# A change to a kernel

A Trainium2 kernel in raw Bass. Each change is traced through the code before it is run; then its result is given, and at the end why.

## The inputs

The reference program's inputs, by name, type and shape:

~~~text
x: float32 [1, 256, 512]
ctx_512: float32 [1, 4096, 128]
L0_xattn_Wq: float32 [2048, 512]
L0_xattn_w_kc_q: float32 [16, 128, 384]
L0_xattn_w_kc_kv: float32 [16, 128, 128]
L0_xattn_W_qr: float32 [16, 384, 64]
L0_xattn_W_kr: float32 [16, 128, 64]
L0_xattn_Wo: float32 [512, 2048]
L0_attn_Wqa: float32 [512, 128]
L0_attn_Wqb: float32 [128, 1536]
L0_attn_Wkva: float32 [512, 192]
L0_attn_Wkvb: float32 [128, 1024]
L0_attn_Wo: float32 [512, 512]
L0_ffn_router_w: float32 [32, 512]
L0_ffn_e_bias: float32 [32]
L0_ffn_W_gate: float32 [32, 512, 256]
L0_ffn_W_up: float32 [32, 512, 256]
L0_ffn_W_down: float32 [32, 256, 512]
L0_ffn_shared_gate: float32 [512, 512]
L0_ffn_shared_up: float32 [512, 512]
L0_ffn_shared_down: float32 [512, 512]
~~~

## The kernel

This version passes the check below. Parts that the changes do not touch are left out, as marked.

~~~python
from contextlib import ExitStack
import numpy as np
import concourse.bass as bass
from concourse import mybir
F32 = mybir.dt.float32
BF16 = mybir.dt.bfloat16
ACT = mybir.ActivationFunctionType
ALU = mybir.AluOpType
AX = mybir.AxisListType
P = 128
T = 256
TT = T // P
D = 512
DC = D // P
L = 4096
LT = L // P
H = 16
NPAIR = H // 2
K = 128
CQ = 384
R = 64
GROUP = 4
SLOTS = 2 * LT // GROUP
HALF = SLOTS // 2
VW = 2 * K + 1
NH2 = 16
PE2, NOPE = 64, 32
QW = PE2 + NOPE
V2 = 32
E = 32
FI = 256
FC = FI // P
CAP = 10
SLOT = 32
GE = P // SLOT
NG = E // GE
W_GU = DC * 2 * FI
W_EXP = W_GU + FC * D
RING = 11
RING_LOW = 8
QK_BUFS, SM_BUFS = 4, 5
SH_EARLY = 2
XPW = E * CAP + SLOT - CAP
ROUTE_GROUPS, TOP_GROUPS, TOP_EXPERTS, ROUTE_SCALE = 8, 3, 4, 2.5
NEG = -3.0e38
EPS = 1e-5
C_ID, C_MASK, C_EARLY, C_ONES, C_IOTA, C_COS, C_SIN = 0, 128, 512, 640, 768, 784, 1040
C_END = 1296
W_PAIR = DC * 2 * K + (CQ // P) * 2 * K + (CQ // P) * 2 * R
# ... lines 50 to 64 left out
PLAN, AUX = aux_plan()
LAST_KEY = max(n for s in PLAN for n, step in s if step[0] == "k")
LAST_MAX = max(n for s in PLAN for n, step in s if step[0] == "m")
# ... lines 68 to 84 left out
ROPE_AFTER, PER_ROPE = 18, 8
BEFORE = before_loop()
PAIR_BUFS = 6
def wait(eng, sem, value):
    if isinstance(value, int) and value <= 0:
        return
    eng.wait_ge(sem, value)
def wait_apart(eng, sem, value, passed):
    if not isinstance(value, int):
        eng.wait_ge(sem, value)
        eng.sem_inc(passed, 1)
    else:
        wait(eng, sem, value)
def layer(nc, a, out, stage=3):
    with ExitStack() as ctx:
        def sb(name, shape, dt=F32):
            return ctx.enter_context(nc.sbuf_tensor(name, shape, dt))
        def ps(name, cols):
            return ctx.enter_context(nc.psum_tensor(name, [P, cols], F32))
        def sem(name):
            return ctx.enter_context(nc.semaphore(name))
        top = [0]
        arena = sb("arena", [P, 53100])
        def cut(cols, at=None):
            o = top[0] if at is None else at
            if at is None:
                top[0] += cols
            return arena[:, o:o + cols]
        vx = cut(LT * VW // 2).bitcast(BF16).rearrange("p (t w) -> p t w", w=VW)
        kt_hi = cut(L // 2).bitcast(BF16)
        kt_lo = cut(L // 2).bitcast(BF16)
        stage_at = top[0]
# ... lines 117 to 125 left out
        q_at = top[0]
# ... lines 127 to 134 left out
        xnT = cut(DC * T).rearrange("p (c s) -> p c s", c=DC)
        const = cut(C_END)
        w_at = top[0]
# ... lines 138 to 148 left out
        negm = cut(2).bitcast(BF16)
        rsum = cut(2)
        ctx_in = arena[:, k1_at:k1_at + L].rearrange("p (t d) -> p t d", t=LT)
        rope = arena[:, k2_at:k2_at + L].rearrange("p (t c i) -> p t c i", t=LT, c=2)
        kr = arena[:, stage_at:stage_at + 2048].rearrange("p (b t d) -> p b t d", b=2, t=8)
        kr2 = arena[:, stage_at + 2048:stage_at + 4096].rearrange("p (b t d) -> p b t d", b=2, t=8)
        w_pair = arena[:, r_at:r_at + PAIR_BUFS * W_PAIR].rearrange("p (b n) -> p b n", b=PAIR_BUFS)
        wkr_in = arena[:, r_at + PAIR_BUFS * W_PAIR:r_at + PAIR_BUFS * W_PAIR + H * R]
        b_dup = arena[:, r_at + 14080:r_at + 14336].rearrange("p (b n) -> p b n", b=2)
        ctxT = arena[:, q_at + 3072:q_at + 3584].rearrange("p (b n) -> p b n", b=2)
        latT = arena[:, q_at + 3584:q_at + 4096].rearrange("p (b n) -> p b n", b=2)
        w_qb = arena[:, q_at:q_at + 2048].rearrange("p (h w) -> p h w", h=NH2)
        w_kvb = arena[:, q_at + 2048:q_at + 3072]
        w_kb = w_kvb[:, 0:512].rearrange("p (h w) -> p h w", h=NH2)
        w_vb = w_kvb[:, 512:1024]
        qa = arena[:, q_at + 3072:q_at + 3328]
        ckv = arena[:, q_at + 3328:q_at + 3584]
        rope_b = arena[:, q_at + 3584:q_at + 4096].rearrange("p (b n) -> p b n", b=2)
        wa_at = top[0]
        w_a = cut(DC * (P + P + 3 * V2))
        w_qa = w_a[:, 0:512].rearrange("p (c n) -> p c n", c=DC)
        w_kva = w_a[:, 512:1024].rearrange("p (c n) -> p c n", c=DC)
        w_kpe = w_a[:, 1024:1408].rearrange("p (c n) -> p c n", c=DC)
        qhk = arena[:, top[0]:top[0] + 2 * T].rearrange("p (b n) -> p b n", b=2)
        raw = arena[:, top[0]:top[0] + TT * VW].rearrange("p (s w) -> p s w", s=TT)
        wo2 = cut(DC * D).rearrange("p (c n) -> p c n", c=DC)
        high_at = r_at + (RING - RING_LOW) * W_EXP
        qk = arena[:, high_at:high_at + QK_BUFS * 2 * T].rearrange("p (h n) -> p h n", h=QK_BUFS)
        sm = arena[:, high_at + QK_BUFS * 2 * T:high_at + QK_BUFS * 2 * T + SM_BUFS * 3 * P].rearrange("p (h n) -> p h n", h=SM_BUFS)
        pT = arena[:, w_at:w_at + 768].rearrange("p (b n) -> p b n", b=2)
        v2 = arena[:, w_at + 768:w_at + 1792].rearrange("p (s n) -> p s n", s=TT)
        negm2 = arena[:, w_at + 1792:w_at + 1824].rearrange("p (h s) -> p h s", h=NH2)
        sums2 = arena[:, w_at + 1824:w_at + 1856].rearrange("p (s h) -> p s h", h=NH2)
        rsum2 = arena[:, w_at + 1856:w_at + 1888].rearrange("p (s h) -> p s h", h=NH2)
        ring = [arena[:, o:o + W_EXP] for o in [W_EXP * e for e in range(RING_LOW)]
                + [r_at + W_EXP * e for e in range(RING - RING_LOW)]]
        w_router = cut(DC * E).rearrange("p (c e) -> p c e", c=DC)
        bias_e = cut(E)
        sg = arena[:, high_at:high_at + 2048].rearrange("p (c n) -> p c n", c=DC)
# ... lines 188 to 198 left out
        ident = const[:, C_ID:C_ID + P]
        psS = [ps(f"psS{i}", 1024) for i in range(2)]
        psO = [ps(f"psO{i}", 512) for i in range(2)]
        psA = [ps(f"psA{i}", 512) for i in range(2)]
        psE = [psS[0][:, 0:512], psS[0][:, 512:1024]]
        psF = [psS[1][:, 0:512], psS[1][:, 512:1024]]
# ... lines 205 to 220 left out
        qmax_copied = sem("qmax_copied")
        ctx_sum, ctx_done = sem("ctx_sum"), sem("ctx_done")
        ct_mm, ct_copied, lat_mm, lat_copied, o1_mm, x1_done = (
            sem(n) for n in ("ct_mm", "ct_copied", "lat_mm", "lat_copied", "o1_mm", "x1_done"))
        stored = sem("stored")
        ld_wa, ld_wo2, ld_qb, ld_kvb, ld_router, ld_bias = (
            sem(n) for n in ("ld_wa", "ld_wo2", "ld_qb", "ld_kvb", "ld_router", "ld_bias"))
        qa_mm, qa_copied, kpe_mm, kpe_done, kpe_spread, qk_copied, v_mm, v_copied = (
            sem(n) for n in ("qa_mm", "qa_copied", "kpe_mm", "kpe_done", "kpe_spread", "qk_copied", "v_mm", "v_copied"))
        q2_mm, q2_done, s2_mm, s2_max, s2_exp, pT_mm, pT_copied, o2_mm, o2_done, o2T_mm, o2T_copied, x2_mm, x2_done = (
            sem(n) for n in ("q2_mm", "q2_done", "s2_mm", "s2_max", "s2_exp", "pT_mm", "pT_copied", "o2_mm", "o2_done",
                             "o2T_mm", "o2T_copied", "x2_mm", "x2_done"))
        ld_shared = [sem(f"ld_shared{i}") for i in range(3)]
        ld_gu = [sem(f"ld_gu{i}") for i in range(RING)]
        ld_down = [sem(f"ld_down{i}") for i in range(RING)]
        cleared, logit_mm, sig_exp, sel_done, pos_mm, oh_done, ow_done, xp_mm, xp_copied, owT_mm, owT_copied = (
            sem(n) for n in ("cleared", "logit_mm", "sig_exp", "sel_done", "pos_mm", "oh_done", "ow_done", "xp_mm",
                             "xp_copied", "owT_mm", "owT_copied"))
        sh_mm, sh_silu, sh_done, gu_mm, gu_silu, hid_done, hT_mm, hT_copied, y_mm, y_copied, comb_mm, x3_done = (
# ... lines 240 to 244 left out
        def _(sp):
# ... lines 246 to 257 left out
            def copy_keys(q):
                for j in range(2):
                    src = slice(R * j, R * j + R)
                    wait_apart(sp, s_free, q * AUX + LAST_KEY + 1, sp_passed)
                    wait_apart(sp, s_scores, (q - 1) * SLOTS + HALF * (j + 1), sp_passed)
                    sp.dma_start(k1[0:R, j, :], k_hi[src, :]).then_inc(k_copied[j], 16)
                    sp.dma_start(k1[R:2 * R, j, :], k_lo[src, :]).then_inc(k_copied[j], 16)
                    sp.dma_start(k2[0:R, j, :], k_hi[src, :]).then_inc(k_copied[j], 16)
                    sp.dma_start(q1[:, j, :], q1_all[:, bass.ds(q * 2 + j, 1), :].rearrange("p a s -> p (a s)")).then_inc(k_copied[j], 16)
                    sp.dma_start(q2[0:R, j, :], q2_all[0:R, bass.ds(q * 2 + j, 1), :].rearrange("p a s -> p (a s)")).then_inc(k_copied[j], 16)
# ... lines 268 to 271 left out
            sp.wait_ge(qlo_done, H)
            sp.dma_start(w_a, a["w_a"]).then_inc(ld_wa, 16)
            sp.dma_start(w_router, a["w_router"]).then_inc(ld_router, 16)
            sp.dma_start(bias_e, a["e_bias"].partition_broadcast(P)).then_inc(ld_bias, 16)
# ... lines 276 to 279 left out
            sp.wait_ge(s_pv, NPAIR * SLOTS)
            sp.dma_start(w_qb, a["w_qb"]).then_inc(ld_qb, 16)
            sp.dma_start(w_kvb, a["w_kvb"]).then_inc(ld_kvb, 16)
            sp.wait_ge(ctx_done, H)
            sp.dma_start(wo2, a["w_o2"]).then_inc(ld_wo2, 16)
            def load_expert(e, part, done):
                sp.dma_start(ring[e % RING][:, part], a["w_exp"][e][:, part]).then_inc(done[e % RING], 16)
            gate_up, down = slice(0, W_GU), slice(W_GU, W_EXP)
            for e in range(RING):
# ... lines 289 to 291 left out
                load_expert(e, down, ld_down)
            sp.wait_ge(pT_mm, NH2)
            for i, w in enumerate((sg, su)):
                sp.dma_start(w, a["w_shared"][i]).then_inc(ld_shared[i], 16)
# ... lines 296 to 309 left out
        def _(pool):
            for n in range(4):
                if n == 0:
                    pool.wait_ge(ld_ctx, 16)
                    pool.wait_ge(ld_rope, 16)
                wait(pool, kr_done, n - 1)
                t = slice(8 * n, 8 * n + 8)
                for half in range(2):
# ... lines 318 to 320 left out
                    nc.gpsimd.tensor_tensor(kr2[:, n % 2, :, o].rearrange("p t (i e) -> p t i e", e=2),
                                            ctx_in[:, t, i].rearrange("p t (i e) -> p t i e", e=2),
                                            sin, ALU.mult).then_inc(rot_done, 1)
            def bring(q):
                wait_apart(pool, s_aux, (q - 1) * AUX + LAST_MAX + 1, pool_passed)
                h = q * 2
                nc.gpsimd.tensor_copy(q_max, q1_all[:, bass.ds(h, 2), :]).then_inc(qmax_copied, 1)
                nc.gpsimd.tensor_copy(wkr_now[:, 0, :], wkr_hi[:, bass.ds(q * P, P)]).then_inc(qmax_copied, 1)
                nc.gpsimd.tensor_copy(wkr_now[:, 1, :], wkr_lo[:, bass.ds(q * P, P)]).then_inc(qmax_copied, 1)
            pool.wait_ge(qhi_done, 2)
            pool.wait_ge(wkr_split, 2)
            bring(0)
            pool.wait_ge(kr_done, 4)
            pool.wait_ge(qmax_copied, 3)
            one2 = float(np.array([0x3F803F80], np.uint32).view(np.float32)[0])
            nc.gpsimd.memset(arena[R:R + 1, k2_at:k2_at + L], one2).then_inc(ones_done, 1)
            pool.wait_ge(ones_done, 1)
            def normalise(h):
                o = ctx_all[:, :, bass.ds(h, 1), :].rearrange("p s a d -> p (s a) d")
                wait_apart(pool, s_rsum, h + 1, pool_passed)
                nc.gpsimd.tensor_tensor(o, raw[:, :, 0:K], raw[:, :, K + 1:VW], ALU.add).then_inc(ctx_sum, 1)
                wait_apart(pool, ctx_sum, h + 1, pool_passed)
                nc.gpsimd.tensor_tensor(o, o, rsum.unsqueeze(2).to_broadcast([P, TT, K]), ALU.mult).then_inc(ctx_done, 1)
            pool.wait_ge(qhi_done, H)
            bring(1)
            normalise(0)
            with pool.Fori(2, NPAIR) as q:
                bring(q)
                normalise(q * 2 - 3)
                normalise(q * 2 - 2)
            for h in range(H - 3, H):
                normalise(h)
            pool.wait_ge(q2_mm, NH2)
            nc.gpsimd.memset(arena[:, q_at:q_at + 2048], 0.0).then_inc(cleared, 1)
            pool.wait_ge(x2_mm, 1)
            nc.gpsimd.memset(xpT[:, :, E * CAP:XPW], 0.0).then_inc(cleared, 1)
        @block.scalar
        def _(act):
            def std(n):
                act.wait_ge(ln_var, n)
                nc.scalar.activation(mv.rearrange("p (s c) -> p s c", c=4)[:, 0:TT, 2], mv.rearrange("p (s c) -> p s c", c=4)[:, 0:TT, 1], ACT.Sqrt).then_inc(ln_std, 1)
                for s in range(TT):
                    act.wait_ge(ln_tr, TT * (n - 1) + s + 1)
                    nc.scalar.copy(xnT[:, :, P * s:P * s + P], psE[s].rearrange("p (c s) -> p c s", c=DC)).then_inc(ln_T, 1)
            std(1)
            def rope_high(n):
                act.wait_ge(kr_done, n + 1)
                nc.scalar.copy(vx[:, 8 * n:8 * n + 8, 0:K], kr[:, n % 2]).then_inc(vhi_done, 1)
                act.wait_ge(krT_done, n + 1)
                nc.scalar.copy(kt_hi[:, 1024 * n:1024 * n + 1024], psS[0][:, :]).then_inc(kthi_done, 1)
                if n == 0:
                    act.wait_ge(ld_wkr, 16)
                    nc.scalar.copy(wkr_hi, wkr_in).then_inc(wkr_split, 1)
            def query(what, h):
                if what == "hk":
                    act.wait_ge(qhk_mm, h + 1)
                    wait(act, q_mm, h - 1)
                    nc.scalar.copy(qhk[:, h % 2, :], psO[h % 2][:, 0:T]).then_inc(qhk_copied, 1)
                elif what == "b":
                    act.wait_ge(b_mm, h + 1)
                    nc.scalar.copy(b_dup[:, h % 2, :].rearrange("p (a r) -> p a r", a=2),
                                   psF[h % 2][:, 0:R].unsqueeze(1).to_broadcast([P, 2, R])).then_inc(b_copied, 1)
                else:
                    act.wait_ge(q_mm, h + 1)
                    nc.scalar.copy(q1_all[:, h, :], psF[h % 2][:, T:2 * T]).then_inc(qhi_done, 1)
            def aux(q, n, step):
                if step[0] == "k":
                    act.wait_ge(s_aux, q * AUX + n + 1)
                    wait(act, k_copied[0], q * 80)
                    wait(act, k_copied[1], q * 80)
                    nc.scalar.copy(k_hi[:, 512 * step[1]:512 * step[1] + 512], psA[n % 2][:, :]).then_inc(s_khi, 1)
                elif step[0] == "t":
                    act.wait_ge(s_aux, q * AUX + n + 1)
                    nc.scalar.copy(q2[R:R + 1, step[1], :], psA[n % 2][R:R + 1, 0:T]).then_inc(s_free, 1)
            def head_out(p, j):
                hd = p * 2 + j
                act.wait_ge(s_pv, hd * HALF + HALF)
                wait(act, ctx_done, hd)
                for st in range(TT):
                    nc.scalar.copy(raw[:, st, :], psO[st][:, 0:VW]).then_inc(s_out, 1)
            def body(p, ahead=True):
                for s in range(SLOTS):
                    t = p * SLOTS + s
# ... lines 404 to 427 left out
            for h in range(H):
                act.wait_ge(ct_mm, h + 1)
                wait(act, lat_mm, h - 1)
                nc.scalar.copy(ctxT[:, h % 2, :], psS[0][:, 512 * (h % 2):512 * (h % 2) + T]).then_inc(ct_copied, 1)
            std(2)
            act.wait_ge(qa_mm, 1)
            nc.scalar.copy(qa, psA[0][:, 0:T]).then_inc(qa_copied, 1)
            act.wait_ge(qa_mm, 2)
            nc.scalar.copy(ckv, psA[1][:, 0:T]).then_inc(qa_copied, 1)
            def nope_part(h):
                act.wait_ge(q2_mm, h + 1)
                wait(act, s2_mm, h - QK_BUFS + 1)
                nc.scalar.copy(qk[PE2:QW, h % QK_BUFS, :], psE[h % 2][PE2:QW, :]).then_inc(qk_copied, 1)
                if h == 0:
                    for st in range(TT):
                        act.wait_ge(v_mm, st + 1)
                        nc.scalar.copy(v2[:, st, :], psA[st][:, :]).then_inc(v_copied, 1)
            def exps(h):
                m = sm[:, h % SM_BUFS, :]
                act.wait_ge(s2_max, h + 1)
                nc.scalar.activation(m[:, 0:P], m[:, 0:P], ACT.Exp, bias=negm2[:, h, 0:1],
                                     accum_out=sums2[:, 0, h:h + 1]).then_inc(s2_exp, 1)
                nc.scalar.activation(m[:, P:3 * P], m[:, P:3 * P], ACT.Exp, bias=negm2[:, h, 1:2],
                                     accum_out=sums2[:, 1, h:h + 1]).then_inc(s2_exp, 1)
            def weights_back(h):
                act.wait_ge(pT_mm, h + 1)
                wait(act, o2_mm, h - 1)
                nc.scalar.copy(pT[:, h % 2, :], psA[h % 2][:, 0:3 * P]).then_inc(pT_copied, 1)
            act.wait_ge(kpe_done, 1)
            nc.scalar.copy(qk[0:PE2, 1:QK_BUFS, T:2 * T], qk[0:PE2, 0:1, T:2 * T].to_broadcast([PE2, QK_BUFS - 1, T])).then_inc(kpe_spread, 1)
            for i in range(NH2 + 3):
                if i < NH2:
                    nope_part(i)
                if i >= 3:
                    weights_back(i - 3)
                if 0 <= i - 1 < NH2:
                    exps(i - 1)
            act.wait_ge(o2T_mm, 1)
            nc.scalar.copy(xnT.rearrange("p c s -> p (c s)"), psS[0][:, :]).then_inc(o2T_copied, 1)
            std(3)
            def group_silu(g):
                act.wait_ge(gu_mm, g + 1)
                wait(act, hT_mm, g - 1)
                nc.scalar.activation(hid[:, g % 2, :], psF[g % 2][:, 0:FI], ACT.Silu).then_inc(gu_silu, 1)
            def group_back(g):
                act.wait_ge(hT_mm, g + 1)
                wait(act, y_mm, g - 1)
                nc.scalar.copy(hT[:, g % 2].rearrange("p c n -> p (c n)"), psE[g % 2][:, 0:FI]).then_inc(hT_copied, 1)
            def weights_by_slot():
                for i in range(NG // 2):
                    act.wait_ge(owT_mm, i + 1)
                    nc.scalar.copy(owT[:, 2 * i:2 * i + 2, :].rearrange("p g t -> p (g t)"), psA[i % 2][:, :]).then_inc(owT_copied, 1)
            act.wait_ge(logit_mm, 1)
            nc.scalar.activation(small[0], psA[0][:, 0:TT * E], ACT.Exp, scale=-1.0).then_inc(sig_exp, 1)
            for i in range(DC):
                if i == SH_EARLY:
                    for c in range(DC):
                        act.wait_ge(xp_mm, c + 1)
                        nc.scalar.copy(xpT[:, c, 0:E * CAP], psE[c % 2][:, 0:E * CAP]).then_inc(xp_copied, 1)
                    group_silu(0)
                    weights_by_slot()
# ... lines 489 to 495 left out
        def _(dve):
            def low_query(h):
                dve.wait_ge(qhi_done, h + 1)
                nc.vector.tensor_tensor(q2_all[0:R, h, :], psF[h % 2][0:R, T:2 * T], q1_all[0:R, h, :], ALU.subtract).then_inc(qlo_done, 1)
            steps = [0]
            def link(ins):
                steps[0] += 1
                ins.then_inc(dve_step, 1)
                dve.wait_ge(dve_step, steps[0])
            def layernorm(n):
                st = bn[:, 0:12].rearrange("p (s c) -> p s c", c=6)
                m = mv.rearrange("p (s c) -> p s c", c=4)
                for s in range(TT):
                    link(nc.vector.bn_stats(st[:, s, :], x[:, s, :]))
                for s in range(TT):
                    link(nc.vector.bn_aggr(m[:, s, 0:2], st[:, s, :]))
                nc.vector.tensor_scalar_add(m[:, 0:TT, 1], m[:, 0:TT, 1], EPS).then_inc(ln_var, 1)
                dve.wait_ge(ln_std, n)
                link(nc.vector.reciprocal(m[:, 0:TT, 3], m[:, 0:TT, 2]))
                for s in range(TT):
                    nc.vector.tensor_scalar(xn[:, s, :], x[:, s, :], m[:, s, 0:1], m[:, s, 3:4],
                                            ALU.subtract, ALU.mult).then_inc(ln_xn, 1)
            dve.wait_ge(ld_const, 16)
            nc.vector.tensor_copy(ident_b, ident).then_inc(ident_done, 1)
            link(nc.vector.memset(vx[:, :, K:K + 1], 1.0))
            dve.wait_ge(ld_x, 16)
            layernorm(1)
            def rope_rows(n):
                t = slice(8 * n, 8 * n + 8)
                if n == 0:
                    dve.wait_ge(ld_ctx, 16)
                    dve.wait_ge(ld_rope, 16)
                wait(dve, vhi_done, n - 1)
                wait(dve, krT_done, n - 1)
                link(nc.vector.tensor_tensor(kr[:, n % 2].rearrange("p t (i e) -> p t i e", e=2),
                                             ctx_in[:, t, :].rearrange("p t (i e) -> p t i e", e=2),
                                             rope[:, t, 0, :].unsqueeze(3).to_broadcast([P, 8, 64, 2]), ALU.mult))
                dve.wait_ge(rot_done, 2 * n + 2)
                nc.vector.tensor_tensor(kr[:, n % 2], kr[:, n % 2], kr2[:, n % 2], ALU.add).then_inc(kr_done, 1)
            def rope_low(n):
                t = slice(8 * n, 8 * n + 8)
                dve.wait_ge(vhi_done, n + 1)
                nc.vector.tensor_tensor(vx[:, t, K + 1:VW], kr[:, n % 2], vx[:, t, 0:K], ALU.subtract).then_inc(vlo_done, 1)
                dve.wait_ge(vlo_done, n + 1)
                dve.wait_ge(kthi_done, n + 1)
                nc.vector.tensor_tensor(kt_lo[:, 1024 * n:1024 * n + 1024], psS[0][:, :],
                                        kt_hi[:, 1024 * n:1024 * n + 1024], ALU.subtract).then_inc(ktlo_done, 1)
                if n == 0:
                    dve.wait_ge(wkr_split, 1)
                    nc.vector.tensor_tensor(wkr_lo, wkr_in, wkr_hi, ALU.subtract).then_inc(wkr_split, 1)
            def aux(q, n, step):
# ... lines 547 to 549 left out
                if step[0] == "k":
                    c = slice(512 * step[1], 512 * step[1] + 512)
                    dve.wait_ge(s_khi, q * 8 + step[1] + 1)
                    nc.vector.tensor_tensor(k_lo[:, c], psA[n % 2][:, :], k_hi[:, c], ALU.subtract).then_inc(s_free, 1)
                elif step[0] == "m":
                    _, c, j, st = step
                    nc.vector.reduce_max(maxes[:, TT * j + st, c:c + 1], psA[n % 2][:, :], AX.X).then_inc(s_free, 1)
                if n == LAST_MAX:
                    dve.wait_ge(s_free, q * AUX + n + 1)
# ... lines 559 to 561 left out
            def one_over_sum(p, j):
                hd = p * 2 + j
                dve.wait_ge(s_out, hd * 2 + 2)
                wait(dve, ctx_done, hd)
                nc.vector.reciprocal(rsum, raw[:, :, K]).then_inc(s_rsum, 1)
            def body(p, ahead=True):
                for s in range(SLOTS):
                    t = p * SLOTS + s
# ... lines 570 to 595 left out
            for h in range(H):
                dve.wait_ge(lat_mm, h + 1)
                wait(dve, o1_mm, h - 1)
                nc.vector.tensor_copy(latT[:, h % 2, :], psA[h % 2][:, 0:T]).then_inc(lat_copied, 1)
            dve.wait_ge(o1_mm, H)
            for st in range(TT):
                ins = nc.vector.tensor_tensor(x[:, st, :], psO[st][:, :], x[:, st, :], ALU.add)
            ins.then_inc(x1_done, 1)
            dve.wait_ge(x1_done, 1)
            layernorm(2)
            cos2, sin2 = const[:, C_COS:C_COS + T], const[:, C_SIN:C_SIN + T]
            def roped(out_ap, bank, b):
                link(nc.vector.tensor_tensor(out_ap, bank[0:PE2, 0:T], cos2[0:PE2, :], ALU.mult))
                link(nc.vector.tensor_tensor(rope_b[0:PE2, b, :], bank[0:PE2, T:2 * T], sin2[0:PE2, :], ALU.mult))
                return nc.vector.tensor_tensor(out_ap, out_ap, rope_b[0:PE2, b, :], ALU.add)
            dve.wait_ge(kpe_mm, 1)
            roped(qk[0:PE2, 0, T:2 * T], psO[0], 0).then_inc(kpe_done, 1)
            dve.wait_ge(kpe_done, 1)
            scale = float(np.float32(1.0) / np.sqrt(np.float32(QW)))
            for h in range(NH2 + 1):
                if h < NH2:
                    dve.wait_ge(q2_mm, h + 1)
                    wait(dve, s2_mm, h - QK_BUFS + 1)
                    roped(qk[0:PE2, h % QK_BUFS, 0:T], psE[h % 2], h % 2).then_inc(q2_done, 1)
                if h:
                    g = h - 1
                    m = sm[:, g % SM_BUFS, :]
                    dve.wait_ge(s2_mm, h)
                    wait(dve, pT_mm, g - SM_BUFS + 1)
                    link(nc.vector.scalar_tensor_tensor(m, psF[g % 2][:, 0:3 * P], scale, const[:, C_MASK:C_MASK + 3 * P], ALU.mult, ALU.add))
                    nc.vector.tensor_reduce(negm2[:, g, 0:1], m[:, 0:P], AX.X, ALU.max, negate=True)
                    nc.vector.tensor_reduce(negm2[:, g, 1:2], m[:, P:3 * P], AX.X, ALU.max, negate=True).then_inc(s2_max, 1)
            dve.wait_ge(s2_exp, 2 * NH2)
            link(nc.vector.reciprocal(rsum2.rearrange("p s h -> p (s h)"), sums2.rearrange("p s h -> p (s h)")))
            dve.wait_ge(o2_mm, NH2)
            for st in range(TT):
                nc.vector.tensor_tensor(xn[:, st, :].rearrange("p (h v) -> p h v", h=NH2), psO[st][:, :].rearrange("p (h v) -> p h v", h=NH2),
                                        rsum2[:, st, :].unsqueeze(2).to_broadcast([P, NH2, V2]), ALU.mult).then_inc(o2_done, 1)
            dve.wait_ge(x2_mm, 1)
            for st in range(TT):
# ... lines 636 to 639 left out
            def te(i):
                return small[i].rearrange("p (t e) -> p t e", t=TT)
            def first(out_ap, v, width, count, tmp):
                top8, gt, eq, cum, left = tmp
                n = slice(0, width)
# ... lines 645 to 695 left out
            for t in range(TT):
                dve.wait_ge(oh_done, t + 1)
                nc.vector.tensor_tensor(ow[:, t, :, 0:CAP], oh[:, t, :].rearrange("p (e s) -> p e s", e=E),
                                        te(5)[:, t, :].unsqueeze(2).to_broadcast([P, E, CAP]), ALU.mult).then_inc(ow_done, 1)
            def shared_product(i):
                dve.wait_ge(sh_silu, i + 1)
                nc.vector.tensor_tensor(hs[:, i, :], sh_bank[i][:, T:2 * T], hs[:, i, :], ALU.mult).then_inc(sh_done, 1)
            for i in range(SH_EARLY):
                shared_product(i)
            for g in range(NG):
                dve.wait_ge(gu_silu, g + 1)
                nc.vector.tensor_tensor(hid[:, g % 2, :], psF[g % 2][:, FI:2 * FI], hid[:, g % 2, :], ALU.mult).then_inc(hid_done, 1)
                dve.wait_ge(y_mm, g + 1)
                wait(dve, comb_mm, g - 1)
                nc.vector.tensor_copy(y[:, g % 2, :], psA[g % 2][:, :]).then_inc(y_copied, 1)
                if g == 0:
                    for i in range(SH_EARLY, DC):
# ... lines 713 to 718 left out
        def _(pe):
            mm = nc.tensor.matmul
            def xn_transposes(n):
                for s in range(TT):
                    pe.wait_ge(ln_xn, TT * (n - 1) + s + 1)
                    for c in range(DC):
                        last = nc.tensor.transpose(psE[s][:, P * c:P * c + P], xn[:, s, P * c:P * c + P], ident)
                    last.then_inc(ln_tr, 1)
# ... lines 727 to 729 left out
            def rope_transposes(n):
                pe.wait_ge(kr_done, n + 1)
                wait(pe, ktlo_done, n)
                for i in range(8):
                    last = nc.tensor.transpose(psS[0][:, P * i:P * i + P], kr[:, n % 2, i, :], ident)
                last.then_inc(krT_done, 1)
            def query(what, h, c=0):
# ... lines 737 to 754 left out
                else:
                    pe.wait_ge(b_copied, h + 1)
                    pe.wait_ge(qhk_copied, h + 1)
                    mm(psF[h % 2][:, T:2 * T], b_dup[:, h % 2, :], qhk[:, h % 2, :], start=True, stop=True).then_inc(q_mm, 1)
            def aux(q, n, step):
                bank = psA[n % 2]
                wait(pe, s_free, q * AUX + n - 1)
                if step[0] == "k":
# ... lines 763 to 766 left out
                    mm(bank[:, :], wkr_now[:, 0, :], kt_lo[:, c], start=False, stop=False)
                    mm(bank[:, :], wkr_now[:, 1, :], kt_hi[:, c], start=False, stop=True).then_inc(s_aux, 1)
                elif step[0] == "m":
                    _, c, j, st = step
                    if j == 0 and st == 0:
                        pe.wait_ge(s_khi, q * 8 + c + 1)
                    r = slice(R * j, R * j + R)
                    mm(bank[:, :], q_max[r, j, P * st:P * st + P], k_hi[r, 512 * c:512 * c + 512], start=True, stop=True).then_inc(s_aux, 1)
                else:
                    j = step[1]
# ... lines 777 to 780 left out
            def aux_part(q, s, part):
                for n, step in PLAN[s][part]:
                    aux(q, n, step)
# ... lines 784 to 797 left out
            def context_hi(p, s):
                g, t = s % HALF, p * SLOTS + s
                pe.wait_ge(s_phi, t + 1)
                for st in range(TT):
                    if g == 0:
                        wait(pe, s_out, p * 4 + 2 * (s // HALF) - 1 + st)
                    for i in range(GROUP):
                        mm(psO[st][:, 0:VW], p_hi[:, s % 2, T * i + P * st:T * i + P * st + P], vx[:, GROUP * g + i, :],
                           start=g == 0 and i == 0, stop=False)
            def context_lo(p, s):
                g, t = s % HALF, p * SLOTS + s
                pe.wait_ge(s_plo, t + 1)
                for i in range(GROUP):
                    for st in range(TT):
                        last = mm(psO[st][:, 0:K + 1], p_lo[:, s % 2, T * i + P * st:T * i + P * st + P], vx[:, GROUP * g + i, 0:K + 1],
                                  start=False, stop=g == HALF - 1 and i == GROUP - 1)
                last.then_inc(s_pv, 1)
            def body(p, ahead=True):
                for s in range(SLOTS):
                    if s < SLOTS - 1 or ahead:
# ... lines 818 to 850 left out
            for h in range(H + 2):
# ... lines 852 to 856 left out
                if 1 <= h <= H:
                    g = h - 1
                    pe.wait_ge(ct_copied, g + 1)
                    wait(pe, lat_copied, g - 1)
                    mm(psA[g % 2][:, 0:T], wkv[:, g, :], ctxT[:, g % 2, :], start=True, stop=True).then_inc(lat_mm, 1)
                if h >= 2:
                    g = h - 2
# ... lines 864 to 867 left out
            xn_transposes(2)
            pe.wait_ge(ln_T, 2 * TT)
            pe.wait_ge(ld_wa, 16)
            pe.wait_ge(lat_copied, H)
            for n, w in enumerate((w_qa, w_kva)):
                for c in range(DC):
                    last = mm(psA[n][:, 0:T], w[:, c, :], xnT[:, c, :], start=c == 0, stop=c == DC - 1)
                last.then_inc(qa_mm, 1)
            pe.wait_ge(x1_done, 1)
            for n, o in ((0, NOPE), (1, 0)):
                for c in range(DC):
                    last = mm(psO[0][0:PE2, T * n:T * n + T], w_kpe[:, c, o:o + PE2], xnT[:, c, :], start=c == 0, stop=c == DC - 1)
            last.then_inc(kpe_mm, 1)
            pe.wait_ge(qa_copied, 2)
            pe.wait_ge(ld_kvb, 16)
            def values():
                for st in range(TT):
                    mm(psA[st][:, :], ckv[:, P * st:P * st + P], w_vb, start=True, stop=True).then_inc(v_mm, 1)
            def queries(h):
                if h == 0:
                    pe.wait_ge(ld_qb, 16)
                wait(pe, q2_done, h - 1)
                wait(pe, qk_copied, h - 1)
                bank = psE[h % 2]
                mm(bank[0:QW, 0:T], w_qb[:, h, NOPE:P], qa, start=True, stop=True)
                mm(bank[0:PE2, T:2 * T], w_qb[:, h, 0:PE2], qa, start=True, stop=True)
                mm(bank[PE2:QW, T:2 * T], w_kb[:, h, :], ckv, start=True, stop=True).then_inc(q2_mm, 1)
            def scores2(h):
                if h == 0:
                    pe.wait_ge(kpe_spread, 1)
                pe.wait_ge(q2_done, h + 1)
                pe.wait_ge(qk_copied, h + 1)
                wait(pe, s2_max, h - 1)
                q, k = qk[0:QW, h % QK_BUFS, 0:T], qk[0:QW, h % QK_BUFS, T:2 * T]
                mm(psF[h % 2][:, 0:P], q[:, 0:P], k[:, 0:P], start=True, stop=True)
                mm(psF[h % 2][:, P:3 * P], q[:, P:T], k, start=True, stop=True).then_inc(s2_mm, 1)
            def transposes2(h):
                if h == 0:
                    pe.wait_ge(v_copied, TT)
                pe.wait_ge(s2_exp, 2 * h + 2)
                wait(pe, pT_copied, h - 1)
                for i in range(3):
                    last = nc.tensor.transpose(psA[h % 2][:, P * i:P * i + P], sm[:, h % SM_BUFS, P * i:P * i + P], ident)
                last.then_inc(pT_mm, 1)
            def values2(h):
                pe.wait_ge(pT_copied, h + 1)
                w = slice(V2 * h, V2 * h + V2)
                mm(psO[0][:, w], pT[:, h % 2, 0:P], v2[:, 0, w], start=True, stop=True)
                mm(psO[1][:, w], pT[:, h % 2, P:2 * P], v2[:, 0, w], start=True, stop=False)
                mm(psO[1][:, w], pT[:, h % 2, 2 * P:3 * P], v2[:, 1, w], start=False, stop=True).then_inc(o2_mm, 1)
            for h in range(NH2 + 5):
                if h < NH2:
                    queries(h)
# ... lines 921 to 946 left out
            def shared_hidden(i):
                for n, w in enumerate((sg, su)):
                    if i == 0:
                        pe.wait_ge(ld_shared[n], 16)
                    for c in range(DC):
                        last = mm(sh_bank[i][:, T * n:T * n + T], w[:, c, P * i:P * i + P], xnT[:, c, :], start=c == 0, stop=c == DC - 1)
                last.then_inc(sh_mm, 1)
            def shared_out(i):
                if i == 0:
                    pe.wait_ge(ld_shared[2], 16)
                pe.wait_ge(sh_done, i + 1)
                for st in range(TT):
                    mm(psO[st][:, :], hs[:, i, P * st:P * st + P], sd[:, i, :], start=False, stop=False)
# ... lines 960 to 965 left out
            mm(psA[1][:, E:2 * E], ones, chosen[:, 0, :], start=True, stop=False)
            mm(psA[1][:, E:2 * E], early, chosen[:, 1, :], start=False, stop=True).then_inc(pos_mm, 1)
            pe.wait_ge(oh_done, TT)
            pe.wait_ge(cleared, 2)
# ... lines 970 to 974 left out
            def weights_by_slot():
                pe.wait_ge(ow_done, TT)
                for i in range(NG // 2):
                    wait(pe, owT_copied, i - 1)
                    for n in range(2):
                        for st in range(TT):
                            o = T * n + P * st
                            last = nc.tensor.transpose(psA[i % 2][:, o:o + P], ow[:, st, GE * (2 * i + n):GE * (2 * i + n + 1), :].rearrange("p e s -> p (e s)"), ident)
                    last.then_inc(owT_mm, 1)
            pe.wait_ge(xp_copied, DC)
            def gate_up(g):
                pe.wait_ge(sh_done, min(g, 1) + 1)
                wait(pe, hid_done, g - 1)
                for j in range(GE):
                    e = GE * g + j
                    pe.wait_ge(ld_gu[e % RING], 16 * (e // RING + 1))
                for c in range(DC):
                    for j in range(GE):
                        e = GE * g + j
                        last = mm(psF[g % 2][SLOT * j:SLOT * j + SLOT, :], xpT[:, c, CAP * e:CAP * e + SLOT], ring[e % RING][:, 2 * FI * c:2 * FI * (c + 1)],
                                  start=c == 0, stop=c == DC - 1)
                last.then_inc(gu_mm, 1)
# ... lines 997 to 1016 left out
            def combine(g):
                if g == 0:
                    pe.wait_ge(sh_done, DC)
                pe.wait_ge(y_copied, g + 1)
                for st in range(TT):
                    last = mm(psO[st][:, :], owT[:, g, P * st:P * st + P], y[:, g % 2, :], start=g == 0, stop=g == NG - 1)
                last.then_inc(comb_mm, 1)
# ... lines 1024 to 1036 left out
def constants():
# ... lines 1038 to 1040 left out
    causal = np.where(i[:, None] >= i[None, :], 0, NEG)
    c[:, C_MASK:C_MASK + P] = causal
    c[:, C_MASK + 2 * P:C_MASK + 3 * P] = causal
    c[:, C_EARLY:C_EARLY + P] = i[:, None] < i[None, :]
    c[:, C_ONES:C_ONES + P] = 1
    c[:, C_IOTA:C_IOTA + 16] = np.arange(16)
    inv = (np.float32(10000.0) ** (-np.arange(0, 64, 2, dtype=np.float32) / np.float32(64))).astype(np.float32)
    ang = (np.arange(T, dtype=np.float32)[:, None] * inv[None, :]).astype(np.float32)
    c[0:32, C_COS:C_COS + T] = c[32:64, C_COS:C_COS + T] = np.cos(ang).T
    c[64:96, C_COS:C_COS + T] = 1
    c[0:32, C_SIN:C_SIN + T] = -np.sin(ang).T
    c[32:64, C_SIN:C_SIN + T] = np.sin(ang).T
    inv = (np.float32(1.0) / np.float32(10000.0) ** (np.arange(0, K, 2, dtype=np.float32) / np.float32(K))).astype(np.float32)
    ang = (np.arange(L, dtype=np.float32)[:, None] * inv[None, :]).astype(np.float32)
    sin = np.sin(ang)
    sin[:, 0:32] *= -1
    rope = np.stack([np.cos(ang), sin], 1).reshape(LT, P, 2, 64).transpose(1, 0, 2, 3)
    return c, np.ascontiguousarray(rope, np.float32)
def rows(w, parts=P):
    return np.asarray(w).reshape(-1, parts, w.shape[1]).transpose(1, 0, 2)
def lay_out(i):
    g = {k: np.asarray(v) for k, v in i.items()}
    const, rope = constants()
    arrays = {"x": g["x"], "const": const, "rope": rope}
# ... lines 1065 to 1068 left out
    arrays["w_pair"] = np.stack([np.concatenate([
        wq[:, :, 2 * K * n:2 * K * n + 2 * K].reshape(P, -1),
        wk[:, :, 2 * n:2 * n + 2].reshape(P, -1), wr[:, :, 2 * n:2 * n + 2].reshape(P, -1)], 1) for n in range(NPAIR)])
    arrays["w_kr"] = g["L0_xattn_W_kr"].transpose(1, 0, 2).reshape(P, H * R)
    arrays["w_kv"] = g["L0_xattn_w_kc_kv"].transpose(2, 0, 1)
    arrays["w_o1"] = rows(g["L0_xattn_Wo"].T)
    kva = g["L0_attn_Wkva"]
    kpe = kva[:, P:]
    even, odd = kpe[:, 0::2], kpe[:, 1::2]
    arrays["w_a"] = np.concatenate([rows(g["L0_attn_Wqa"]).reshape(P, -1), rows(kva[:, :P]).reshape(P, -1),
                                    rows(np.concatenate([odd, even, odd], 1)).reshape(P, -1)], 1)
    qb = g["L0_attn_Wqb"].reshape(P, NH2, QW)
    pe = qb[:, :, NOPE:]
    arrays["w_qb"] = np.concatenate([pe[:, :, 1::2], pe[:, :, 0::2], pe[:, :, 1::2], qb[:, :, :NOPE]], 2)
    kvb = g["L0_attn_Wkvb"].reshape(P, NH2, NOPE + V2)
    arrays["w_kvb"] = np.concatenate([kvb[:, :, :NOPE].reshape(P, -1), kvb[:, :, NOPE:].reshape(P, -1)], 1)
    arrays["w_o2"] = rows(g["L0_attn_Wo"])
    arrays["w_router"] = rows(g["L0_ffn_router_w"].T)
    arrays["e_bias"] = g["L0_ffn_e_bias"]
    arrays["w_shared"] = np.stack([rows(g[f"L0_ffn_shared_{n}"].T) for n in ("gate", "up", "down")])
    up = [g[f"L0_ffn_W_{n}"].reshape(E, DC, P, FI) for n in ("gate", "up")]
    down = g["L0_ffn_W_down"].reshape(E, FC, P, D).transpose(0, 2, 1, 3).reshape(E, P, -1)
    arrays["w_exp"] = np.concatenate([np.concatenate(up, 3).transpose(0, 2, 1, 3).reshape(E, P, -1), down], 2)
    return {k: np.ascontiguousarray(v) for k, v in arrays.items()}
def kernel(**inputs):
    import concourse.bacc as bacc
    from concourse.bass_utils import run_bass_kernel_spmd
    nc = bacc.Bacc("TRN2", target_bir_lowering=False, num_devices=1)
    arrays = lay_out(inputs)
    aps = {n: nc.dram_tensor(n, v.shape, F32, kind="ExternalInput").ap() for n, v in arrays.items()}
    out = nc.dram_tensor("out", (1, T, D), F32, kind="ExternalOutput").ap()
    layer(nc, aps, out)
    r = run_bass_kernel_spmd(nc, [arrays], core_ids=[0])
    return r.results[0]["out"]
~~~

## The check

Each version is built for the chip and then run in the instruction-level simulator with its race detector on. The run must end, and the outputs must be finite and agree with the reference within bounds. A version can fail by a data race, a semaphore race, a deadlock, NaN or inf, wrong values, a read of memory that it has not written, or a refusal by the build. The simulator fills memory that was never written with NaN and refuses most reads of bytes that still belong to an earlier tile.

## Change 1, to the kernel above

~~~diff
--- before.py
+++ after.py
@@ -104,7 +104,7 @@
         def sem(name):
             return ctx.enter_context(nc.semaphore(name))
         top = [0]
-        arena = sb("arena", [P, 53100])
+        arena = sb("arena", [P, 53200])
         def cut(cols, at=None):
             o = top[0] if at is None else at
             if at is None:
@@ -158,23 +158,22 @@
         ctxT = arena[:, q_at + 3072:q_at + 3584].rearrange("p (b n) -> p b n", b=2)
         latT = arena[:, q_at + 3584:q_at + 4096].rearrange("p (b n) -> p b n", b=2)
         w_qb = arena[:, q_at:q_at + 2048].rearrange("p (h w) -> p h w", h=NH2)
-        w_kvb = arena[:, q_at + 2048:q_at + 3072]
-        w_kb = w_kvb[:, 0:512].rearrange("p (h w) -> p h w", h=NH2)
-        w_vb = w_kvb[:, 512:1024]
-        qa = arena[:, q_at + 3072:q_at + 3328]
-        ckv = arena[:, q_at + 3328:q_at + 3584]
-        rope_b = arena[:, q_at + 3584:q_at + 4096].rearrange("p (b n) -> p b n", b=2)
+        w_kvb = arena[:, q_at + 2048:q_at + 3584]
+        w_qn, w_kn, w_vb = w_kvb[:, 0:512], w_kvb[:, 512:1024], w_kvb[:, 1024:1536]
+        qa = arena[:, q_at + 3584:q_at + 3840]
+        ckv = arena[:, q_at + 3840:q_at + 4096]
         wa_at = top[0]
-        w_a = cut(DC * (P + P + 3 * V2))
+        w_a = cut(DC * 3 * P)
         w_qa = w_a[:, 0:512].rearrange("p (c n) -> p c n", c=DC)
         w_kva = w_a[:, 512:1024].rearrange("p (c n) -> p c n", c=DC)
-        w_kpe = w_a[:, 1024:1408].rearrange("p (c n) -> p c n", c=DC)
+        w_kpe = w_a[:, 1024:1536].rearrange("p (c n) -> p c n", c=DC)
         qhk = arena[:, top[0]:top[0] + 2 * T].rearrange("p (b n) -> p b n", b=2)
         raw = arena[:, top[0]:top[0] + TT * VW].rearrange("p (s w) -> p s w", s=TT)
         wo2 = cut(DC * D).rearrange("p (c n) -> p c n", c=DC)
         high_at = r_at + (RING - RING_LOW) * W_EXP
         qk = arena[:, high_at:high_at + QK_BUFS * 2 * T].rearrange("p (h n) -> p h n", h=QK_BUFS)
         sm = arena[:, high_at + QK_BUFS * 2 * T:high_at + QK_BUFS * 2 * T + SM_BUFS * 3 * P].rearrange("p (h n) -> p h n", h=SM_BUFS)
+        rope_b = arena[:, high_at + 4096:high_at + 4096 + 2 * T].rearrange("p (b n) -> p b n", b=2)
         pT = arena[:, w_at:w_at + 768].rearrange("p (b n) -> p b n", b=2)
         v2 = arena[:, w_at + 768:w_at + 1792].rearrange("p (s n) -> p s n", s=TT)
         negm2 = arena[:, w_at + 1792:w_at + 1824].rearrange("p (h s) -> p h s", h=NH2)
@@ -227,6 +226,7 @@
             sem(n) for n in ("ld_wa", "ld_wo2", "ld_qb", "ld_kvb", "ld_router", "ld_bias"))
         qa_mm, qa_copied, kpe_mm, kpe_done, kpe_spread, qk_copied, v_mm, v_copied = (
             sem(n) for n in ("qa_mm", "qa_copied", "kpe_mm", "kpe_done", "kpe_spread", "qk_copied", "v_mm", "v_copied"))
+        nope_mm, q2_turned, kpe_turned = sem("nope_mm"), sem("q2_turned"), sem("kpe_turned")
         q2_mm, q2_done, s2_mm, s2_max, s2_exp, pT_mm, pT_copied, o2_mm, o2_done, o2T_mm, o2T_copied, x2_mm, x2_done = (
             sem(n) for n in ("q2_mm", "q2_done", "s2_mm", "s2_max", "s2_exp", "pT_mm", "pT_copied", "o2_mm", "o2_done",
                              "o2T_mm", "o2T_copied", "x2_mm", "x2_done"))
@@ -350,6 +350,10 @@
                 normalise(q * 2 - 2)
             for h in range(H - 3, H):
                 normalise(h)
+            for h in range(NH2):
+                pool.wait_ge(q2_turned, 2 * h + 2)
+                q = qk[0:PE2, h % QK_BUFS, 0:T]
+                nc.gpsimd.tensor_tensor(q, q, rope_b[0:PE2, h % 2, :], ALU.add).then_inc(q2_done, 1)
             pool.wait_ge(q2_mm, NH2)
             nc.gpsimd.memset(arena[:, q_at:q_at + 2048], 0.0).then_inc(cleared, 1)
             pool.wait_ge(x2_mm, 1)
@@ -435,13 +439,13 @@
             act.wait_ge(qa_mm, 2)
             nc.scalar.copy(ckv, psA[1][:, 0:T]).then_inc(qa_copied, 1)
             def nope_part(h):
-                act.wait_ge(q2_mm, h + 1)
+                act.wait_ge(nope_mm, h // 4 + 1)
                 wait(act, s2_mm, h - QK_BUFS + 1)
-                nc.scalar.copy(qk[PE2:QW, h % QK_BUFS, :], psE[h % 2][PE2:QW, :]).then_inc(qk_copied, 1)
+                nc.scalar.copy(qk[PE2:QW, h % QK_BUFS, :], psA[1][NOPE * (h % 4):NOPE * (h % 4 + 1), :]).then_inc(qk_copied, 1)
                 if h == 0:
                     for st in range(TT):
                         act.wait_ge(v_mm, st + 1)
-                        nc.scalar.copy(v2[:, st, :], psA[st][:, :]).then_inc(v_copied, 1)
+                        nc.scalar.copy(v2[:, st, :], psF[st][:, :]).then_inc(v_copied, 1)
             def exps(h):
                 m = sm[:, h % SM_BUFS, :]
                 act.wait_ge(s2_max, h + 1)
@@ -452,7 +456,7 @@
             def weights_back(h):
                 act.wait_ge(pT_mm, h + 1)
                 wait(act, o2_mm, h - 1)
-                nc.scalar.copy(pT[:, h % 2, :], psA[h % 2][:, 0:3 * P]).then_inc(pT_copied, 1)
+                nc.scalar.copy(pT[:, h % 2, :], psA[0][:, 0:3 * P]).then_inc(pT_copied, 1)
             act.wait_ge(kpe_done, 1)
             nc.scalar.copy(qk[0:PE2, 1:QK_BUFS, T:2 * T], qk[0:PE2, 0:1, T:2 * T].to_broadcast([PE2, QK_BUFS - 1, T])).then_inc(kpe_spread, 1)
             for i in range(NH2 + 3):
@@ -604,19 +608,22 @@
             dve.wait_ge(x1_done, 1)
             layernorm(2)
             cos2, sin2 = const[:, C_COS:C_COS + T], const[:, C_SIN:C_SIN + T]
-            def roped(out_ap, bank, b):
-                link(nc.vector.tensor_tensor(out_ap, bank[0:PE2, 0:T], cos2[0:PE2, :], ALU.mult))
-                link(nc.vector.tensor_tensor(rope_b[0:PE2, b, :], bank[0:PE2, T:2 * T], sin2[0:PE2, :], ALU.mult))
-                return nc.vector.tensor_tensor(out_ap, out_ap, rope_b[0:PE2, b, :], ALU.add)
+            def turn(out_ap, bank, b, done):
+                nc.vector.tensor_tensor(out_ap, bank[0:PE2, 0:T], cos2[0:PE2, :], ALU.mult).then_inc(done, 1)
+                nc.vector.tensor_tensor(rope_b[0:PE2, b, :], bank[PE2:P, 0:T], sin2[PE2:P, :], ALU.mult).then_inc(done, 1)
             dve.wait_ge(kpe_mm, 1)
-            roped(qk[0:PE2, 0, T:2 * T], psO[0], 0).then_inc(kpe_done, 1)
+            kpe = qk[0:PE2, 0, T:2 * T]
+            turn(kpe, psO[0], 0, kpe_turned)
+            dve.wait_ge(kpe_turned, 2)
+            nc.vector.tensor_tensor(kpe, kpe, rope_b[0:PE2, 0, :], ALU.add).then_inc(kpe_done, 1)
             dve.wait_ge(kpe_done, 1)
             scale = float(np.float32(1.0) / np.sqrt(np.float32(QW)))
             for h in range(NH2 + 1):
                 if h < NH2:
                     dve.wait_ge(q2_mm, h + 1)
                     wait(dve, s2_mm, h - QK_BUFS + 1)
-                    roped(qk[0:PE2, h % QK_BUFS, 0:T], psE[h % 2], h % 2).then_inc(q2_done, 1)
+                    wait(dve, q2_done, h - 1)
+                    turn(qk[0:PE2, h % QK_BUFS, 0:T], psE[h % 2], h % 2, q2_turned)
                 if h:
                     g = h - 1
                     m = sm[:, g % SM_BUFS, :]
@@ -874,27 +881,28 @@
                     last = mm(psA[n][:, 0:T], w[:, c, :], xnT[:, c, :], start=c == 0, stop=c == DC - 1)
                 last.then_inc(qa_mm, 1)
             pe.wait_ge(x1_done, 1)
-            for n, o in ((0, NOPE), (1, 0)):
-                for c in range(DC):
-                    last = mm(psO[0][0:PE2, T * n:T * n + T], w_kpe[:, c, o:o + PE2], xnT[:, c, :], start=c == 0, stop=c == DC - 1)
+            for c in range(DC):
+                last = mm(psO[0][:, 0:T], w_kpe[:, c, :], xnT[:, c, :], start=c == 0, stop=c == DC - 1)
             last.then_inc(kpe_mm, 1)
             pe.wait_ge(qa_copied, 2)
             pe.wait_ge(ld_kvb, 16)
             def values():
                 for st in range(TT):
-                    mm(psA[st][:, :], ckv[:, P * st:P * st + P], w_vb, start=True, stop=True).then_inc(v_mm, 1)
+                    mm(psF[st][:, :], ckv[:, P * st:P * st + P], w_vb, start=True, stop=True).then_inc(v_mm, 1)
             def queries(h):
                 if h == 0:
                     pe.wait_ge(ld_qb, 16)
-                wait(pe, q2_done, h - 1)
-                wait(pe, qk_copied, h - 1)
-                bank = psE[h % 2]
-                mm(bank[0:QW, 0:T], w_qb[:, h, NOPE:P], qa, start=True, stop=True)
-                mm(bank[0:PE2, T:2 * T], w_qb[:, h, 0:PE2], qa, start=True, stop=True)
-                mm(bank[PE2:QW, T:2 * T], w_kb[:, h, :], ckv, start=True, stop=True).then_inc(q2_mm, 1)
+                if h % 4 == 0:
+                    wait(pe, qk_copied, h)
+                    w = slice(NOPE * h, NOPE * (h + 4))
+                    mm(psA[1][:, 0:T], w_qn[:, w], qa, start=True, stop=True)
+                    mm(psA[1][:, T:2 * T], w_kn[:, w], ckv, start=True, stop=True).then_inc(nope_mm, 1)
+                wait(pe, q2_turned, 2 * h - 2)
+                mm(psE[h % 2][:, 0:T], w_qb[:, h, :], qa, start=True, stop=True).then_inc(q2_mm, 1)
             def scores2(h):
                 if h == 0:
                     pe.wait_ge(kpe_spread, 1)
+                    pe.wait_ge(v_copied, TT)
                 pe.wait_ge(q2_done, h + 1)
                 pe.wait_ge(qk_copied, h + 1)
                 wait(pe, s2_max, h - 1)
@@ -902,12 +910,10 @@
                 mm(psF[h % 2][:, 0:P], q[:, 0:P], k[:, 0:P], start=True, stop=True)
                 mm(psF[h % 2][:, P:3 * P], q[:, P:T], k, start=True, stop=True).then_inc(s2_mm, 1)
             def transposes2(h):
-                if h == 0:
-                    pe.wait_ge(v_copied, TT)
                 pe.wait_ge(s2_exp, 2 * h + 2)
-                wait(pe, pT_copied, h - 1)
+                wait(pe, pT_copied, h)
                 for i in range(3):
-                    last = nc.tensor.transpose(psA[h % 2][:, P * i:P * i + P], sm[:, h % SM_BUFS, P * i:P * i + P], ident)
+                    last = nc.tensor.transpose(psA[0][:, P * i:P * i + P], sm[:, h % SM_BUFS, P * i:P * i + P], ident)
                 last.then_inc(pT_mm, 1)
             def values2(h):
                 pe.wait_ge(pT_copied, h + 1)
@@ -1047,9 +1053,8 @@
     inv = (np.float32(10000.0) ** (-np.arange(0, 64, 2, dtype=np.float32) / np.float32(64))).astype(np.float32)
     ang = (np.arange(T, dtype=np.float32)[:, None] * inv[None, :]).astype(np.float32)
     c[0:32, C_COS:C_COS + T] = c[32:64, C_COS:C_COS + T] = np.cos(ang).T
-    c[64:96, C_COS:C_COS + T] = 1
-    c[0:32, C_SIN:C_SIN + T] = -np.sin(ang).T
-    c[32:64, C_SIN:C_SIN + T] = np.sin(ang).T
+    c[64:96, C_SIN:C_SIN + T] = -np.sin(ang).T
+    c[96:128, C_SIN:C_SIN + T] = np.sin(ang).T
     inv = (np.float32(1.0) / np.float32(10000.0) ** (np.arange(0, K, 2, dtype=np.float32) / np.float32(K))).astype(np.float32)
     ang = (np.arange(L, dtype=np.float32)[:, None] * inv[None, :]).astype(np.float32)
     sin = np.sin(ang)
@@ -1076,12 +1081,12 @@
     kpe = kva[:, P:]
     even, odd = kpe[:, 0::2], kpe[:, 1::2]
     arrays["w_a"] = np.concatenate([rows(g["L0_attn_Wqa"]).reshape(P, -1), rows(kva[:, :P]).reshape(P, -1),
-                                    rows(np.concatenate([odd, even, odd], 1)).reshape(P, -1)], 1)
+                                    rows(np.concatenate([even, odd, odd, even], 1)).reshape(P, -1)], 1)
     qb = g["L0_attn_Wqb"].reshape(P, NH2, QW)
     pe = qb[:, :, NOPE:]
-    arrays["w_qb"] = np.concatenate([pe[:, :, 1::2], pe[:, :, 0::2], pe[:, :, 1::2], qb[:, :, :NOPE]], 2)
+    arrays["w_qb"] = np.concatenate([pe[:, :, i::2] for i in (0, 1, 1, 0)], 2)
     kvb = g["L0_attn_Wkvb"].reshape(P, NH2, NOPE + V2)
-    arrays["w_kvb"] = np.concatenate([kvb[:, :, :NOPE].reshape(P, -1), kvb[:, :, NOPE:].reshape(P, -1)], 1)
+    arrays["w_kvb"] = np.concatenate([qb[:, :, :NOPE].reshape(P, -1), kvb[:, :, :NOPE].reshape(P, -1), kvb[:, :, NOPE:].reshape(P, -1)], 1)
     arrays["w_o2"] = rows(g["L0_attn_Wo"])
     arrays["w_router"] = rows(g["L0_ffn_router_w"].T)
     arrays["e_bias"] = g["L0_ffn_e_bias"]
~~~

### Trace

1. The hunks in order.
   - Arena: 53100 to 53200 columns.
   - Views: `w_kvb` becomes q_at+2048..3584 (1536 columns, split into `w_qn`, `w_kn`, `w_vb`). `qa` moves to q_at+3584..3840 and `ckv` to q_at+3840..4096. `w_a` becomes 1536 columns and `w_kpe` 4x128. `rope_b` moves to high_at+4096..4608.
   - Semaphores: `nope_mm`, `q2_turned` and `kpe_turned` are new.
   - Pool: 16 in-place adds `q + rope_b`, which increment `q2_done`.
   - ACT: `nope_part` reads psA[1] in 32-partition strips, the values are copied from psF, and `weights_back` reads psA[0].
   - DVE: `roped` becomes `turn`, reading banks at partitions 0:64 and 64:128.
   - PE: one 128-row key product, values into psF, nope products for four heads into psA[1], one query product per head, and transposes into psA[0] only.
   - Constants and weight layout: sine rows move to 64..127, and the `w_a`, `w_qb` and `w_kvb` columns are reordered.

2. Arena size. 53200 x 4 = 212800 bytes per partition. The Trainium skill's SBUF page gives about 208 KiB usable, so next to nothing remains beside this tensor. `w_a` grows by 128 columns while the arena grows by 100, so 28 columns must come from earlier slack. Several cuts are in lines left out, so the final `top[0]` cannot be formed. No refusal is shown by the printed lines.

3. Who else uses q_at+2048..4096? Among the unchanged views there are `ctxT` = q_at+3072..3584 (two buffers of 256) and `latT` = q_at+3584..4096. Before the change `w_kvb` ended at q_at+3072, exactly where `ctxT` starts, and `qa` and `ckv` lay on `ctxT`. Now `w_kvb` columns 1024..1535, which are `w_vb`, lie on both buffers of `ctxT`, and `qa` and `ckv` lie on `latT`.

4. `qa` and `ckv` over `latT`: can ACT overwrite a latent that a matmul still reads? ACT writes `qa` after `act.wait_ge(qa_mm, 1)`. The `qa_mm` matmuls follow the whole `for h in range(H + 2)` loop on PE, and matmuls complete in program order there, so the o1 reads of `latT` are over. DVE's last write is covered by `pe.wait_ge(lat_copied, H)` before those matmuls. This overlap is ordered.

5. `w_kvb` over `ctxT`: when does its DMA start? The SP lines are `sp.wait_ge(s_pv, NPAIR * SLOTS)`, then the `w_qb` DMA, then `sp.dma_start(w_kvb, a["w_kvb"])`, and only afterwards `sp.wait_ge(ctx_done, H)`. SLOTS = 2*32/4 = 16, so the wait is for 128, the last context matmul of pair 7. Nothing waits on `ct_copied`, `lat_mm` or `lat_copied` between that and the DMA. The lines left out of SP just above the wait come before it.

6. When is `ctxT` in use? ACT runs `for h in range(H)`: `act.wait_ge(ct_mm, h + 1)`, then the copy into `ctxT[:, h % 2, :]`. PE then waits `ct_copied` g+1 and multiplies by `ctxT[:, g % 2, :]`.
   - h=0: ACT writes q_at+3072..3328.
   - h=1: ACT writes q_at+3328..3584.
   - h=2: ACT waits `lat_mm` 1 and rewrites the first buffer.
   - h=15: ACT writes the second buffer for the last time, and lat matmul 15 reads it.

   ACT's loop comes after its head bodies. The last head's `head_out` waits `s_pv` at 15*8+8 = 128, the value that releases SP. So these copies happen after that point, beside the DMA.

7. Could some other wait order the DMA with the copies? The printed wait on `ld_kvb` is PE's `pe.wait_ge(ld_kvb, 16)`, placed after the qa and kpe products, hence after every lat matmul. ACT's copy loop waits only `ct_mm` and `lat_mm`. Some PE lines of that loop are left out (852 to 856), and the diff changes none of them. Before the change no wait on `ld_kvb` was needed there, since the two ranges were disjoint. The DMA's write and the ACT writes and PE reads of q_at+3072..3584 therefore have no order in either direction. The skill's overview says the engines run in parallel and synchronize only through semaphores. This is a data race whatever the timing. If the DMA lands first, `w_vb` is overwritten with context; if it lands between, the context fed to `wkv` is damaged.

8. `rope_b` at high_at+4096 = r_at+13312. `qk` takes 2048 columns and `sm` 1920, ending at high_at+3968, so neither meets it. `wkr_in` at r_at+13056..14080 does, but was consumed at the start. Ring slots 8..10 end at r_at+9216. The load of the third shared weight is in lines left out, so its address and time are not judged.

9. The Pool adds. `pool.wait_ge(q2_turned, 2 * h + 2)` needs both DVE products of head h. All operands are SBUF at partition 0, legal for GpSimd. `rope_b[h % 2]` is rewritten only after `wait(dve, q2_done, h - 1)`: h=2 waits for 1, the add of head 0. The `qk` slot is reused after `s2_mm` h-3. These close.

10. DVE `turn` reads one PSUM input at 64:128 and SBUF sine at 64:128, with output at 0:64. Two SBUF inputs in differing quadrants do not occur. Rows even, odd, odd, even with -sin at 64..95 and sin at 96..127 give even*cos - odd*sin and odd*cos + even*sin. The key and query layouts agree.

11. PSUM. psE[h % 2] is rewritten after `q2_turned` 2h-2: h=2 needs 2, head 0's pair. psA[1] at h=4 is rewritten after `qk_copied` 4, and at h=12 after 12. psA[0] takes transposes h after `pT_copied` h. psF takes scores after `v_copied` 2. No bank conflict is seen.

12. Progress. `queries(8)` needs `nope_part(7)`, which on ACT comes after `exps(5)` and `weights_back(3)`. Those need scores 5 and transposes 3 issued earlier on PE. The loop that places these calls, and `values()`, is left out, so a deadlock can be neither shown nor excluded.

13. Weighing. The overlap of the `w_kvb` DMA with `ctxT` is certain from printed views and waits, and it is met in the cross-attention output phase, before the changed attention begins. Hidden space and schedule are only possible faults. The forecast is that the race detector reports the DMA into q_at+3072..3584 against the `ctxT` accesses; wrong values would be a later consequence.

Verdict before the run: it fails with a data race (chance of passing: 4 in 100).

### Result

The version failed with a data race.

~~~text
RaceCondition: Single-core race (core 0)
WRITE(arena) without proper synchronization with prior op WRITE(arena) that updates ld_kvb to 16, but this WRITE only waited on ld_kvb >= 0. The prior op is SDMA packets on HWDGE queue of SP (qSPDynamicHW) engines 0,1,2,3,4,5,6,7,8,9,10,11,12,13,14,15 (#99 on engine 0).
Prior Instruction I-159 :  SP DMACopy out=[dt.float32@arena_set+26640:[[53200, 128], [1, 1536]]] in=[dt.float32@w_kvb_set:[[1536, 128], [1, 1536]]] queue=qSPDynamicHW mode=Copy oob_is_err=True cce_op=AluOpType.bypass single_packet=False ant_dge_precooked=True  update:S[ld_kvb]+=16
Current Instruction I-976 : ACT TensorCopy wait:S[ct_mm]>=1 out=[dt.float32@arena_set+27664:[[53200, 128], [1, 256]]] in=[dt.float32@psS0_set:[[1024, 128], [1, 256]]]  update:S[ct_copied]++1
~~~

## Trying a fix

Steps 5 to 7 found this fault. The prior DMA writes `w_kvb`, columns 26640 to 28176; I-976 is ACT's first `ctxT` copy at 27664, which is 26640 + 1024, the start of `w_vb`. The load must follow the last `ctxT` read, which `lat_mm` at H marks.

~~~diff
--- before.py
+++ after.py
@@ -280,7 +280,8 @@
             sp.wait_ge(s_pv, NPAIR * SLOTS)
             sp.dma_start(w_qb, a["w_qb"]).then_inc(ld_qb, 16)
-            sp.dma_start(w_kvb, a["w_kvb"]).then_inc(ld_kvb, 16)
             sp.wait_ge(ctx_done, H)
             sp.dma_start(wo2, a["w_o2"]).then_inc(ld_wo2, 16)
+            sp.wait_ge(lat_mm, H)
+            sp.dma_start(w_kvb, a["w_kvb"]).then_inc(ld_kvb, 16)
             def load_expert(e, part, done):
                 sp.dma_start(ring[e % RING][:, part], a["w_exp"][e][:, part]).then_inc(done[e % RING], 16)
~~~

Each increment of `lat_mm` follows PE's wait on `ct_copied`, so the count H orders every `ctxT` write and read before the DMA. PE asks for `ld_kvb` only after that loop, so the new wait should close no cycle, unless a left-out line needs a later SP load. No columns are added. The remaining risks are hidden tenants of `rope_b` and the left-out loop, where `queries` now needs four heads of `qk_copied`. A pass is more likely than not. Chance of passing: 77 in 100.

The patched version passed the check.

The pass confirms that `sp.wait_ge(lat_mm, H)` orders the load after every `ctxT` access and closes no cycle in the simulator; the patched version was not run on a chip. The patch cures the fault. It gives up the load's overlap with the latent loop, and later SP loads queue behind the wait. Only `w_vb` needs it: the first 1024 columns could load early, as a separate DMA with its own count.

## Why change 1 failed

The deciding rule comes from the message and the code: a write over bytes that a DMA writes must be ordered after that DMA's completion, usually by a wait on its semaphore, or the DMA must be held until the earlier users of those bytes are done. Before the change disjoint columns protected the copy loop, since `w_kvb` ended where `ctxT` starts.

A chip could be harmed too: context may overwrite `w_vb`, or the load may damage a context before its matmul. Only a landing after the last `ctxT` read would be harmless, and in the failing version no wait enforces it.

The trace in hindsight. The forecast before the run was right, and steps 3 and 5 to 7 decided it. Step 2's space doubt is settled for the build, since the version ran with 53200 columns. Steps 8 and 12 rested on left-out lines and said so; the patched version keeps `rope_b`, the three-part `w_kvb` and the query schedule, so its pass shows no deadlock or race there in the simulator, and nothing for the chip.

To carry over. When a buffer that an early DMA fills is widened or moved inside a hand-cut arena, recompute its columns against every view that may be in use between the issue of the DMA and the wait for it, and find the wait that orders each overlap.
